# A change to a kernel

A Trainium2 kernel in raw Bass. Each change is traced through the code before it is run; then its result is given, and at the end why.

## The inputs

From the reference program:

~~~python
kernel_name = 'mk_gnn_preln_d4_gnn_r32_7e534f'
~~~

The reference program's inputs, by name, type and shape:

~~~text
x: float32 [3125, 128]
src: int32 [50000]
dst: int32 [50000]
edge_attr_32: float32 [50000, 32]
edge_attr_64: float32 [50000, 64]
edge_type_5: int32 [50000]
node_type_3: int32 [3125]
L0_gnn_We: float32 [3, 64, 128]
L0_gnn_be: float32 [3, 128]
L0_gnn_W1: float32 [3, 128, 128]
L0_gnn_b1: float32 [3, 128]
L0_gnn_W2: float32 [3, 128, 128]
L0_gnn_b2: float32 [3, 128]
L0_gnn_gamma: float32 [3, 128]
L0_gnn_beta: float32 [3, 128]
L1_gnn_WQ: float32 [5, 128, 128]
L1_gnn_WK: float32 [5, 128, 128]
L1_gnn_WV: float32 [5, 128, 128]
L1_gnn_a_vec: float32 [256]
L2_gnn_W_Q: float32 [3, 8, 16, 16]
L2_gnn_W_K: float32 [3, 8, 16, 16]
L2_gnn_W_V: float32 [3, 8, 16, 16]
L2_gnn_W_edge: float32 [5, 8, 16, 16]
L2_gnn_mu: float32 [8, 5]
L2_gnn_W_out: float32 [128, 128]
L2_gnn_b_out: float32 [128]
L2_gnn_ln1_g: float32 [128]
L2_gnn_ln1_b: float32 [128]
L2_gnn_W1: float32 [128, 512]
L2_gnn_b1: float32 [512]
L2_gnn_W2: float32 [512, 128]
L2_gnn_b2: float32 [128]
L2_gnn_ln2_g: float32 [128]
L2_gnn_ln2_b: float32 [128]
L3_gnn_W1: float32 [128, 288]
L3_gnn_b1: float32 [128]
L3_gnn_W2: float32 [128, 128]
L3_gnn_b2: float32 [128]
L3_gnn_Wu: float32 [128, 128]
L3_gnn_bu: float32 [128]
L3_gnn_gamma: float32 [128]
L3_gnn_beta: float32 [128]
~~~

## The kernel

This version passes the check below. Parts that the changes do not touch are left out, as marked.

~~~python
from contextlib import ExitStack
import numpy as np
import concourse.bass as bass
from concourse import mybir
F32 = mybir.dt.float32
I32 = mybir.dt.int32
BF16 = mybir.dt.bfloat16
U8 = mybir.dt.uint8
ALU = mybir.AluOpType
ACT = mybir.ActivationFunctionType
DVE, PE = mybir.EngineType.DVE, mybir.EngineType.PE
AX = mybir.AxisListType.X
P = 128
N, E, D = 3125, 50000, 128
NBLK = (N + P - 1) // P
NPAD = NBLK * P
LASTROWS = N - (NBLK - 1) * P
EA, EB = 64, 32
NREL, NTYPE, NHEAD = 5, 3, 8
HD = D // NHEAD
FF = 4 * D
EP, EC = 125, 400
B = 4
NT = -(-((E + NBLK * (P - 1)) // P) // (2 * B)) * 2 * B
NB = NT // B
# ... lines 26 to 41 left out
GRP = (NBLK + 3) // 4
NA = 18
# ... lines 44 to 46 left out
def build(nc, a, out):
    ctx = ExitStack()
    with ctx:
# ... lines 50 to 63 left out
        tab3 = dram("table_msg", [NPAD, D])
        ident = sb("ident", [P, P])
        iota_n = sb("iota_n", [P, P])
        ones = sb("ones", [P, P])
        tri = sb("tri", [P, P])
# ... lines 69 to 73 left out
        score = sb("score", [P, NT * NHEAD])
        X = sb("X", [P, NBLK, D])
        HA = sb("HA", [P, NBLK * (D + W2N)])
        H, AG = HA[:, 0:NPAD].rearrange("p (b d) -> p b d", b=NBLK), HA[:, NPAD:NBLK * (D + W2N)]
# ... lines 78 to 89 left out
        oh = sb("oh", [P, 4, B, P])
# ... lines 91 to 93 left out
        ear = sb("ear", [P, 2, B * P])
        small = sb("small", [P, 4, 64])
        small2 = sb("small2", [P, 4, 64])
        small3 = sb("small3", [P, 4, 64])
        small4 = sb("small4", [P, 4, 64])
        gm = sb("gm", [P, 4, B, 10])
        rz = sb("rz", [B * NHEAD, 4, P])
        sf = sb("sf", [B * NHEAD, 2, P])
        stat = sb("stat", [P, 4, 32])
        lnst = sb("lnst", [P, NBLK, 6])
        pcol = sb("pcol", [P, 2])
        wt = sb("wt", [P, 1300])
        bc = sb("bc", [P, 4, D])
        col = sb("col", [P, 16])
        b2row = sb("b2row", [1, D])
        ps = ctx.enter_context(nc.psum_tensor("ps", [P, 8, 512], F32))
        aren = arena[:, :]
        T = [aren[:, i * NPAD:(i + 1) * NPAD] for i in range(5)]
# ... lines 112 to 114 left out
        pn_full, pn_free = sem("node_psum_full"), sem("node_psum_free")
        ln_var, ln_std = sem("variance_ready"), sem("deviation_ready")
        w_in = sem("weights_in")
        t_out = sem("table_out")
# ... lines 119 to 123 left out
        rank_sem, trs_sem = sem("places_chain"), sem("tr_score_chain")
        bn_done = sem("feature_statistics")
# ... lines 126 to 132 stand in the diff
        rel_in = [sem(f"rel_values_in{h}") for h in range(4)]
        rel_out = [sem(f"rel_values_out{h}") for h in range(4)]
# ... lines 135 to 138 left out
        weight_set, vt_ps = sem("att_weight_set"), sem("value_rows_in_psum")
# ... lines 140 to 149 stand in the diff
            def to(self, stage):
                upto = STAGES.index(stage) + 1
                assert upto > self.n, stage
                while self.n < upto:
                    self.n += 1
                    self.eng.drain()
                    self.eng.sem_inc(joined, 1)
                    self.eng.wait_ge(joined, 5 * self.n)
# ... lines 158 to 201 left out
        def run(eng, stages, of=0, head=0):
            deep = max(lag for lag, _ in stages)
            lead = max(head, -(-deep // 4) + 1)
            def turn(r, s):
                parts = [body(t) for lag, body in stages for t in [Batch(r, s, of).back(lag)] if t.real()]
                parts = [part for part in parts if part is not None]
                while parts:
                    parts = [part for part in parts if next(part, "ended") != "ended"]
# ... lines 210 to 244 left out
        qp = Sems("mp", "onehot", "onehotT", "node", "added", "relu", "sums", "acc", gath=True, ea=True)
# ... lines 246 to 255 left out
        fin = sem("result_out")
# ... lines 257 to 277 left out
        agg3 = AG[:, 0:NBLK * (D + 1)].rearrange("p (b w) -> p b w", b=NBLK)
# ... lines 279 to 303 left out
        psf = ps[:, :, :].rearrange("p b c -> p (b c)")
        relsum = psf[:, 0:NPAD].rearrange("p (b d) -> p b d", b=NBLK)
        T3 = [t.rearrange("p (b d) -> p b d", b=NBLK) for t in T]
# ... lines 307 to 316 left out
        flat_ring, flat_msg = (v[:, :, :, :].rearrange("p a b d -> p (a b d)") for v in (ring, msg))
# ... lines 318 to 320 left out
        NP = [T[3 + i // 2][:, i % 2 * (NPAD // 2):(i % 2 + 1) * (NPAD // 2)].bitcast(BF16).rearrange("p (b d) -> p b d", b=NBLK) for i in range(3)]
        n_rest = T3[4][:, NBLK - 4:NBLK, :]
        NED = T[2][0:GT, 0:NG4 * (P + 1)].rearrange("p (g s) -> p g s", g=NG4)
        RSD = T[2][0:GT, 1024:1024 + NG4 * P].rearrange("p (g s) -> p g s", g=NG4)
        kwb = aren[:, NPAD + 1024:NPAD + 1024 + 8 * NREL * D].rearrange("p (s j c) -> p s j c", s=2, j=4)
# ... lines 326 to 332 stand in the diff
        sum_at = 0
        hid_at, out_at, back_at, xt_at = ([GRP + l * (2 * NG + 2 * GRP) + o for l in range(3)] for o in (0, NG, 2 * NG, 2 * NG + GRP))
        hid_done, scaled_act, xt_done = ([GRP + l * (NG + NA + GRP) + o for l in range(3)] for o in (0, NG, NG + NA))
        FULL0, FREE0 = xt_at[2] + GRP, xt_done[2]
# ... lines 337 to 344 left out
        def group_blocks(z):
            return range(4 * z, min(NBLK, 4 * z + 4))
# ... lines 347 to 350 left out
        def table_counts():
            full, free, made = {}, {}, {}
            f, a, d = FULL0, hs_act + NA, hs_dve + NBLK - NA
            for i in range(GRP + 2):
# ... lines 355 to 363 left out
                if i >= 2:
                    for b in group_blocks(i - 2):
                        f, a = f + 1, a + 1
                        full["e", b], free["e", b] = f, a
                    f, d = f + 1, d + 1
# ... lines 369 to 374 stand in the diff
                eng.wait_ge(cent, hs_dve + n - NA)
        def out_block(b):
            return ps[:, b // 4, b % 4 * D:b % 4 * D + D]
        def turned_group(z):
            return slice(z * 512, min(NPAD, z * 512 + 512)), min(512, NPAD - z * 512)
        HID_BANK, OUT_BANK = (7, 0, 1, 2), (3, 4, 5, 6)
        def blocks_scaled(eng, n, l):
            eng.wait_ge(pn_free, scaled_act[l] + min(n, NA))
# ... lines 383 to 386 left out
        def per_feature(v):
            return v.unsqueeze(1).to_broadcast([P, NBLK, D])
        block = ctx.enter_context(nc.Block())
        @block.sync
        def _(sp):
            join = Join(sp)
            w = [0]
            def load(dst, src, **how):
                w[0] += 16
                sp.dma_start(dst, src, **how).then_inc(w_in, 16)
            def landed():
                sp.wait_ge(w_in, w[0])
            def rowbc(q, src):
                load(bc[:, q, :], src.rearrange("(a d) -> a d", a=1).to_broadcast([P, D]))
            def column(j, src):
                load(col[:, j:j + 1], src.rearrange("(d a) -> d a", a=1))
            def table(tab, src, n):
                sp.dma_start(tab.rearrange("(b p) d -> p b d", p=P), src).then_inc(t_out, 16)
                sp.wait_ge(t_out, 16 * n)
# ... lines 406 to 499 left out
            sp.wait_ge(dve_made, gm_set)
            for h in range(NHEAD):
                s = slice(h * HD, (h + 1) * HD)
                load(WQV[s, :, h * HD:(h + 1) * HD], a["L2_gnn_W_Q"][:, h].rearrange("t d f -> d t f"))
                load(WQV[s, :, D + h * HD:D + (h + 1) * HD], a["L2_gnn_W_V"][:, h].rearrange("t d f -> d t f"))
                load(WKb[s, :, s], a["L2_gnn_W_K"][:, h].rearrange("t d f -> d t f"))
            for h in range(NHEAD):
                s = slice(h * HD, (h + 1) * HD)
# ... lines 508 to 513 stand in the diff
            t2b = tab2.rearrange("(b p r) (w d) -> b p r w d", p=P, r=NREL, w=2)
            for z in range(GRP + 1):
                if z < GRP:
                    for b in group_blocks(z):
                        sp.wait_ge(pn_free, free["qv", b // 2])
                        sp.dma_start(t2b[b][:, :, 1, :], T3[4][:, b, :].unsqueeze(1).to_broadcast([P, NREL, D])).then_inc(t_out, 16)
                if z:
                    for b in group_blocks(z - 1):
                        sp.wait_ge(pn_free, free["e", b])
                        sp.wait_ge(cent, made["e4", z - 1])
                        sp.dma_start(t2b[b][:, :, 0, :], kwb[:, (z - 1) % 2, b % 4, :].rearrange("p (r d) -> p r d", r=NREL)).then_inc(keys_out[(z - 1) % 2], 16)
            sp.wait_ge(keys_out[0], 16 * 13)
# ... lines 526 to 531 stand in the diff
                sp.dma_start(rz[:, k % 4], resets[k * B:(k + 1) * B].rearrange("t h s -> (t h) s")).then_inc(resets_in[k % 4], 16)
            for k in range(4):
                resets_of(k)
            for k in range(NB):
# ... lines 536 to 542 left out
            join.to("tr_zero")
            for k in range(NB):
                sp.wait_ge(values_out[k % 4], 16 * (k // 4 + 1))
# ... lines 546 to 591 stand in the diff
            pool.memset(ones[:, :], 1.0).then_inc(cst, 1)
            pool.iota(idx5[:, 0:NT], pattern=[[1, NT]], base=0, channel_multiplier=0).then_inc(cst, 1)
            pool.memset(ident[:, :], 0.0).then_inc(cst, 1)
            pool.memset(T[2][:, 0:2 * SC * REC], 0.0).then_inc(cst, 1)
            pool.iota(slotr[:, :, :], pattern=[[SC * P, 2], [P, SC]], base=NT * P, channel_multiplier=1).then_inc(cst, 1)
            pool.memset(tri[:, :], 1.0).then_inc(cst, 1)
            pool.memset(fillb, 0.0).then_inc(cst2, 1)
            pool.wait_ge(cst2, 1)
            pool.memset(fillb[:, :, EA + EB + 1:EA + EB + 2], -1.0).then_inc(cst2, 1)
# ... lines 601 to 644 left out
            for k in range(NB):
# ... lines 646 to 648 left out
                for j in range(B):
# ... lines 650 to 658 stand in the diff
            ch = Chain(dve, dve_ch)
            V = nc.vector
            norms = [0]
            def tt(o, x, y, op):
                return V.tensor_tensor(o, x, y, op)
            def norm(src, dst, relu=False, gb=False):
                for _ in norm_parts(src, dst, relu, gb):
                    pass
            def norm_parts(src, dst, relu=False, gb=False):
# ... lines 668 to 671 left out
                mean, var, gap = (stat[:, q, 0:NBLK] for q in (0, 1, 2))
# ... lines 673 to 870 left out
            def feature_sums():
                dve.wait_ge(bn_done, NBLK * (norms[0] + 1))
                m0, v0, m1, v1 = (lnst[:, :, c] for c in (1, 2, 4, 5))
                mean, var, gap = (stat[:, q, 0:NBLK] for q in (0, 1, 2))
                ch(tt(mean, m0, m1, ALU.add))
                ch(tt(gap, m0, m1, ALU.subtract))
                ch(tt(var, v0, v1, ALU.add))
                ch(tt(gap, gap, gap, ALU.mult))
                ch(V.scalar_tensor_tensor(var, gap, D / 4, var, ALU.mult, ALU.add))
                ch(V.tensor_scalar(var, var, 1.0 / D, LN_EPS, ALU.mult, ALU.add))
                norms[0] += 1
                dve.sem_inc(ln_var, 1)
                ch(V.tensor_scalar(mean, mean, 0.5, None, ALU.mult))
            def inverse_deviation():
                dve.wait_ge(ln_std, norms[0])
                ch(V.reciprocal(stat[:, 3, 0:NBLK], stat[:, 2, 0:NBLK]))
                dve.sem_inc(rstd_set, 1)
# ... lines 888 to 954 left out
            def split(parts, src, rest):
                ch(V.tensor_copy(parts[0], src))
                ch(tt(rest, src, parts[0], ALU.subtract))
                ch(V.tensor_copy(parts[1], rest))
                ch(tt(parts[2], rest, parts[1], ALU.subtract))
# ... lines 960 to 1109 left out
            for z in range(GRP):
                at, n = turned_group(z)
                dve.wait_ge(pn_free, FREE0 + z + 1)
                V.scalar_tensor_tensor(Xf[:, at], ps[:, z, 0:n], 0.0, Xf[:, at], ALU.max, ALU.add).then_inc(cent, 1)
            for z in range(GRP + 1):
                if z < GRP:
                    at, n = turned_group(z)
# ... lines 1117 to 1131 left out
            for i in range(GRP + 2):
                if i < GRP:
                    at, n = turned_group(i)
# ... lines 1135 to 1137 left out
                    for t in range(NTYPE):
                        V.scalar_tensor_tensor(MXT[:, i % 2, t, 0:n], TROW[:, at], float(t), ps[:, i % 2, 0:n], ALU.is_equal, ALU.mult).then_inc(cent, 1)
                z = i - 2
                if z >= 0:
                    b0, nz = 4 * z, len(group_blocks(z))
                    dve.wait_ge(pn_free, free["qv", group_units(z)[-1]])
                    split([v[:, b0:b0 + nz, :] for v in QB], Qn[:, b0:b0 + nz, :], q_rest[:, 0:nz, :])
                    dve.wait_ge(pn_full, full["e4", z])
                    if z >= 2:
# ... lines 1147 to 1152 stand in the diff
                dve.wait_ge(resets_in[t.s4], t.u * 16 + 16)
                if t.late(2):
                    dve.wait_ge(qm["back"], t.n - 1)
                V.tensor_tensor_scan(sf[:, t.h, :], rz[:, t.s4, :], ps[0:B * NHEAD, 4 + t.h, 0:P], 0.0, ALU.add, ALU.max).then_inc(qm["scanned"], 1)
            def end_onehots(t):
                if t.late(4):
                    dve.wait_ge(qm["sums"], t.n - 3)
                tt(oh[:, t.s4], iota_n[:, :].unsqueeze(1).to_broadcast([P, B, P]),
                   dl_end[:, bass.ds(t.k * B, B)].unsqueeze(2).to_broadcast([P, B, P]), ALU.is_equal).then_inc(qm["onehot"], 1)
# ... lines 1162 to 1183 left out
            def acc_pair(q, agg, w):
                def body(t):
                    dve.wait_ge(q["sums"], t.n + 1)
# ... lines 1187 to 1192 stand in the diff
                s = small3[:, t.s4, 0:B * NHEAD]
# ... lines 1194 to 1196 left out
                dve.wait_ge(qm["node"], t.k + 1)
# ... lines 1198 to 1218 left out
            def tr_logit(t):
# ... lines 1220 to 1232 left out
                dve.sem_inc(qt["logits"], 1)
            def tr_message(t):
                dve.wait_ge(qt["exp"], t.n + 1)
                dve.wait_ge(values_in[t.s4], t.u * 16 + 16)
                tt(msg[:, t.s4, :, 0:D].rearrange("p j (g d) -> p j g d", g=NHEAD),
# ... lines 1238 to 1278 stand in the diff
                if t.late(2):
                    dve.wait_ge(qp["node"], t.n - 1)
                V.tensor_scalar(oN[:, t.h], nrow[:, t.h], iota_p, None, ALU.is_equal).then_inc(qp["onehotT"], 1)
            def mp_add(t):
                dve.wait_ge(qp.gath[t.s4], t.u * (16 * B) + 16 * B)
                dve.wait_ge(qp["node"], t.n + 1)
                if t.late(2):
                    dve.wait_ge(qp["relu"], t.n - 1)
# ... lines 1287 to 1297 stand in the diff
            A = nc.scalar
            pn = [0]
            norms = [0]
            def evac(dst, func, bias=0.0, n=1, width=None):
                act.wait_ge(pn_full, FULL1 + pn[0] + 1)
                src = ps[:, 2 * (pn[0] % 2), 0:width]
                A.activation(dst, src, func, bias=bias).then_inc(pn_free, 1)
                pn[0] += 1
            def turned(dst):
                for g in range((NBLK + 3) // 4):
                    n = min(4, NBLK - 4 * g) * P
                    evac(dst[:, g * 512:g * 512 + n], ACT.Copy, width=n)
                act.wait_ge(pn_free, FREE1 + pn[0])
            def product(dst, func, bias):
                for g in range(NG):
                    evac(dst[:, g * G:(g + 1) * G], func, bias, width=G)
                act.wait_ge(pn_free, FREE1 + pn[0])
            def root():
                norms[0] += 1
                act.wait_ge(ln_var, norms[0])
                A.activation(stat[:, 2, 0:NBLK], stat[:, 1, 0:NBLK], ACT.Sqrt).then_inc(ln_std, 1)
# ... lines 1319 to 1323 left out
            def relu(q):
# ... lines 1325 to 1481 left out
            def tr_exp(t):
# ... lines 1483 to 1485 left out
                A.activation(msg[:, t.s4, :, D:W2N], small3[:, t.s4, 0:B * NHEAD].rearrange("p (j g) -> p j g", j=B), ACT.Exp).then_inc(qt["exp"], 1)
            def tr_rows_in(t):
                if t.late(4):
                    act.wait_ge(qt["onehotT"], t.n - 3)
# ... lines 1490 to 1544 stand in the diff
            M = nc.tensor
            pn = [0]
            def group():
                if pn[0] >= 2:
                    pe.wait_ge(pn_free, FREE1 + pn[0] - 1)
                pn[0] += 1
                return 2 * ((pn[0] - 1) % 2)
            def turn(src, cols=None):
                for g in range((NBLK + 3) // 4):
                    s = group()
                    for j in range(min(4, NBLK - 4 * g)):
                        o = ps[:, s, j * P:(j + 1) * P] if cols is None else ps[0:1, s, j * P:(j + 1) * P]
                        ins = M.transpose(o, src(4 * g + j), ident[:, :])
                    ins.then_inc(pn_full, 1)
            def turn_all(t):
                turn(lambda b: t[:, b, :])
            def product(*terms):
                for g in range(NG):
                    s = group()
                    for n, (w, x) in enumerate(terms):
                        ins = M.matmul(ps[:, s, 0:G], w, x[:, g * G:(g + 1) * G], start=(n == 0), stop=(n == len(terms) - 1))
                    ins.then_inc(pn_full, 1)
            def turned_back(t):
                turn(lambda b: t[:, b * P:(b + 1) * P])
# ... lines 1569 to 1893 left out
            run(pe, [(6, tr_into), (3, tr_lookups)])
# ... lines 1895 to 1932 stand in the diff
                if t.late(2):
                    pe.wait_ge(qp["added"], t.n - 1)
# ... lines 1935 to 1956 stand in the diff
        "L2_gnn_W_Q", "L2_gnn_W_K", "L2_gnn_W_V", "L2_gnn_W_edge", "L2_gnn_mu", "L2_gnn_W_out", "L2_gnn_b_out",
        "L2_gnn_ln1_g", "L2_gnn_ln1_b", "L2_gnn_W1", "L2_gnn_b1", "L2_gnn_W2", "L2_gnn_b2", "L2_gnn_ln2_g", "L2_gnn_ln2_b",
        "L3_gnn_b1", "L3_gnn_b2", "L3_gnn_bu", "L3_gnn_gamma", "L3_gnn_beta"]
_TURNED = {"WKT": ("L1_gnn_WK", (0, 2, 1)), "WQT": ("L1_gnn_WQ", (0, 2, 1)), "W3T": ("L3_gnn_W1", (1, 0)),
# ... lines 1961 to 1976 left out
~~~

## The check

Each version is built for the chip and then run in the instruction-level simulator with its race detector on. The run must end, and the outputs must be finite and agree with the reference within bounds. A version can fail by a data race, a semaphore race, a deadlock, NaN or inf, wrong values, a read of memory that it has not written, or a refusal by the build. The simulator fills memory that was never written with NaN and refuses most reads of bytes that still belong to an earlier tile.

## Change 1, to the kernel above

~~~diff
--- before.py
+++ after.py
@@ -126,7 +126,7 @@
         outs_set, cent, rstd_set = sem("layer_out_set"), sem("node_rows_set"), sem("inverse_deviation_set")
         resets_in = [sem(f"reset_rows_in{h}") for h in range(4)]
         dve_made, pe_made, act_made = sem("dve_made"), sem("pe_made"), sem("act_made")
-        (x_padded, h_ready, slot_fields, ends_set, ends_taken, relv_set, kq_set, sc_set, seg_in, seg_set, gm_set, comb_in, mr_set, node_parts) = range(1, 15)
+        (x_padded, h_ready, slot_fields, ends_set, ends_taken, relv_set, kq_set, sc_set, seg_in, seg_set, gm_set, comb_in, mr_set, mw_cleared, kron_cleared, node_parts) = range(1, 17)
         (rows_turned, ends_turned, relv_ps, kq_ps, sc_turned, seg_back, rel_sums, tr_sums) = range(1, 9)
         (dst_rows, src_rows, key_rows, ends_copied, seg_exp, comb_exp) = range(1, 7)
         rowsd_out = sem("slot_rows_out")
@@ -140,10 +140,7 @@
         nt_ps, nt_free = sem("node_terms_in_psum"), sem("node_terms_taken")
         STAGES = (["slots", "records"]
                   + ["rel_vectors", "tr_values"]
-                  + ["tr_zero", "trB", "tr_mean", "tr_meanT", "tr_mixT", "tr_mix", "tr_norm1", "tr_norm1T",
-                     "tr_hiddenT", "tr_ffT", "tr_ff", "tr_out"]
-                  + ["mp_weights", "mp_T", "mp_node", "mp_table", "mp", "mp_sumT", "mp_msgT", "mp_updT", "mp_upd",
-                     "mp_out"])
+                  + ["tr_zero"])
         class Join:
             def __init__(self, eng):
                 self.eng, self.n = eng, 0
@@ -326,7 +323,16 @@
         kvring = aren[:, NPAD:NPAD + 4 * B * 2 * D].rearrange("p (s j w) -> p s j w", s=4, j=B)
         MXP = T[3][:, 0:NBLK * 3 * NHEAD // 2].bitcast(BF16).rearrange("p (b i g) -> p b i g", b=NBLK, i=3)
         mx_rest = T[3][:, 2 * NPAD // 4:2 * NPAD // 4 + NBLK * NHEAD].rearrange("p (b g) -> p b g", b=NBLK)
-        densum = psf[:, NPAD:NPAD + NBLK * NHEAD].rearrange("p (b g) -> p b g", b=NBLK)
+        Hf = HA[:, 0:NPAD]
+        W_out, W_1, W_2 = wt[:, 0:D], wt[:, D:D + FF], wt[:, D + FF:D + 2 * FF]
+        bout_row, ln2b_row = wt[:, D + 2 * FF:2 * D + 2 * FF], tri[:, :]
+        MW = T[4][:, 1600:1600 + 5 * D]
+        mp_rows = T[4][:, 1600 + 5 * D:1600 + 8 * D].rearrange("p (q d) -> p q d", q=3)
+        W_c = MW[:, 3 * D:4 * D]
+        W2m, b2c, b2wide = flat_msg[:, 0:D], flat_msg[0:NBLK, D:2 * D], small2[:, 3, 0:NBLK]
+        KR = score[0:33, 0:NPAD]
+        DG = gm[:, :, :, :].rearrange("p a b c -> p (a b c)")[0:33, 0:P]
+        hidden = [v[:, 0:2048].rearrange("p (c n) -> p c n", c=4) for v in (oh[:, :, :, :].rearrange("p a b d -> p (a b d)"), flat_ring)]
         in_w = {}
         def layer(l):
             return 3 * D * (l % 2), 2 * (l % 2), 2 * (l % 2)
@@ -369,6 +375,64 @@
                     full["e4", i - 2], made["e4", i - 2] = f, d
             return full, free, made, f, a, d
         full, free, made, FULL1, FREE1, DVE1 = table_counts()
+        def tail_counts():
+            full, free, made = {}, {}, {}
+            f, a, d = FULL1, FREE1, DVE1
+            for i in range(GRP + 1):
+                if i < GRP:
+                    f, a, d = f + 1, a + 1, d + 1
+                    full["mean", i], free["mean", i], made["mean", i] = f, a, d
+                if i:
+                    f += 1
+                    full["mix", i - 1] = f
+            full["w2"], free["w2"], full["wc"], free["wc"] = f + 1, a + 1, f + 2, a + 2
+            f, a = f + 2, a + 2
+            free["s1"], made["mixed"], made["c1"], made["s1"] = a, d, d + GRP, d + GRP + NBLK
+            a, d = a + NA, d + GRP + 2 * NBLK - NA
+            made["h"], made["y"] = d, d + GRP
+            d += 2 * GRP
+            for i in range(GRP + 2):
+                if i < GRP:
+                    f, a = f + 1, a + 1
+                    full["ht", i], free["ht", i] = f, a
+                if 0 <= i - 1 < GRP:
+                    for c in range(4):
+                        f, a = f + 1, a + 1
+                        full["hid", i - 1, c], free["hid", i - 1, c] = f, a
+                if i >= 2:
+                    f += 1
+                    full["ff", i - 2] = f
+            free["s2"], made["c2"], made["x2"], made["c3"], made["s3"] = a, d, d + NBLK, d + NBLK + GRP, d + 2 * NBLK + GRP
+            a, d = a + NBLK, d + 3 * NBLK + GRP - NA
+            free["s3"], made["node"] = a, d
+            a, d = a + NA, d + GRP
+            for i in range(GRP + 1):
+                if i < GRP:
+                    f, a = f + 1, a + 1
+                    full["xt", i], free["xt", i] = f, a
+                if i:
+                    f, a = f + 2, a + 1
+                    full["tab", i - 1], free["tab", i - 1], full["node", i - 1] = f - 1, a, f
+            f, a = f + 1, a + 1
+            full["deg"], free["deg"] = f, a
+            for i in range(GRP + 1):
+                if i < GRP:
+                    f, a = f + 1, a + 1
+                    full["at", i], free["at", i] = f, a
+                if i:
+                    f += 1
+                    full["upd", i - 1] = f
+            free["s4"], made["upd"], made["c4"], made["out"] = a, d, d + GRP, d + GRP + NBLK
+            return full, free, made
+        tfull, tfree, tmade = tail_counts()
+        def mean_bank(z):
+            return 7 if z == 0 else z - 1
+        def by_group(z, buf):
+            return buf[:, 4 * z:4 * z + len(group_blocks(z)), :]
+        def scaled_upto(eng, n, which):
+            eng.wait_ge(pn_free, tfree[which] + min(n, NA))
+            if n > NA:
+                eng.wait_ge(cent, tmade[which] + n - NA)
         def h_scaled(eng, n):
             eng.wait_ge(pn_free, hs_act + min(n, NA))
             if n > NA:
@@ -508,6 +572,8 @@
                 load(WEb[s, :, s], a["L2_gnn_W_edge"][:, h].rearrange("t d f -> d t f"))
             load(muv, a["L2_gnn_mu"].rearrange("h r -> (h r)").rearrange("(a c) -> a c", a=1).to_broadcast([P, NHEAD * NREL]))
             sp.wait_ge(dve_made, mr_set)
+            load(bout_row, a["L2_gnn_b_out"].rearrange("(a d) -> a d", a=1).to_broadcast([P, D]))
+            load(ln2b_row, a["L2_gnn_ln2_b"].rearrange("(a d) -> a d", a=1).to_broadcast([P, D]))
             load(types, a["node_type_3"].rearrange("(a n) -> a n", a=1).to_broadcast([P, N]))
             in_w["tr"] = w[0]
             landed()
@@ -526,6 +592,24 @@
             sp.wait_ge(keys_out[1], 16 * 12)
             sp.wait_ge(t_out, 16 * (7 + NBLK))
             join.to("tr_values")
+            load(W_out, a["L2_gnn_W_out"])
+            load(W_1, a["L2_gnn_W1"])
+            load(W_2.rearrange("p (c n) -> p c n", c=4), a["L2_gnn_W2"].rearrange("(c p) n -> p c n", p=P))
+            for c in range(4):
+                column(1 + c, a["L2_gnn_b1"][c * P:(c + 1) * P])
+            column(5, a["L2_gnn_ln1_b"])
+            column(6, a["L3_gnn_b2"])
+            for q, v in enumerate((a["L2_gnn_ln1_g"], a["L2_gnn_ln1_b"], a["L2_gnn_b2"], a["L2_gnn_ln2_g"])):
+                rowbc(q, v)
+            load(MW[:, D:2 * D], a["W3T"][0:D, :])
+            load(MW[:, 2 * D:3 * D], a["W3T"][D:2 * D, :])
+            load(MW[:, 3 * D:4 * D], a["W32T"])
+            load(MW[:, 4 * D:5 * D], a["WuT"])
+            for q, v in enumerate((a["L3_gnn_gamma"], a["L3_gnn_beta"], a["L3_gnn_b1"])):
+                load(mp_rows[:, q, :], v.rearrange("(a d) -> a d", a=1).to_broadcast([P, D]))
+            sp.wait_ge(dve_made, mw_cleared)
+            load(MW[0:EB, 0:D], a["W3T"][2 * D:2 * D + EB, :])
+            in_w["tail"] = w[0]
             def resets_of(k):
                 if k >= 4:
                     sp.wait_ge(qm["scanned"], k - 3)
@@ -546,46 +630,26 @@
                 if k >= 4:
                     sp.wait_ge(qt["messages"], k - 3)
                 sp.dma_start(ring[:, k % 4, :, 0:D], vals[k].rearrange("p (j d) -> p j d", j=B)).then_inc(values_in[k % 4], 16)
-            join.to("trB")
-            load(wt[:, 0:D], a["L2_gnn_W_out"])
-            load(wt[:, D:D + FF], a["L2_gnn_W1"])
-            load(wt[:, D + FF:D + 2 * FF].rearrange("p (c n) -> p c n", c=4), a["L2_gnn_W2"].rearrange("(c p) n -> p c n", p=P))
-            column(0, a["L2_gnn_b_out"])
-            for c in range(4):
-                column(1 + c, a["L2_gnn_b1"][c * P:(c + 1) * P])
-            column(5, a["L2_gnn_b2"])
-            rowbc(0, a["L2_gnn_ln1_g"])
-            rowbc(1, a["L2_gnn_ln1_b"])
             landed()
-            join.to("tr_norm1")
-            rowbc(0, a["L2_gnn_ln2_g"])
-            rowbc(1, a["L2_gnn_ln2_b"])
-            landed()
-            join.to("tr_out")
-            load(wt[0:EB, 0:D], a["W3T"][2 * D:2 * D + EB, :])
-            load(wt[:, D:2 * D], a["W3T"][0:D, :])
-            load(wt[:, 2 * D:3 * D], a["W3T"][D:2 * D, :])
-            load(wt[:, 3 * D:4 * D], a["W32T"])
-            load(wt[:, 4 * D:5 * D], a["WuT"])
-            column(0, a["L3_gnn_bu"])
-            load(b2row[:, :], a["L3_gnn_b2"].rearrange("(a d) -> a d", a=1))
-            rowbc(0, a["L3_gnn_gamma"])
-            rowbc(1, a["L3_gnn_beta"])
-            rowbc(2, a["L3_gnn_b1"])
-            landed()
-            join.to("mp_node")
-            table(tab3, T3[1], 8 + NBLK)
-            join.to("mp_table")
+            sp.wait_ge(dve_made, kron_cleared)
+            load(KR[32:33, :].rearrange("p (b d) -> p b d", b=NBLK), a["L3_gnn_bu"].rearrange("(a c d) -> a c d", a=1, c=1).to_broadcast([1, NBLK, D]))
+            in_w["kron"] = w[0]
+            t3v = tab3.rearrange("(b p) d -> p b d", p=P)
+            for z in range(GRP):
+                sp.wait_ge(pn_free, tfree["tab", z])
+                sp.dma_start(by_group(z, t3v), by_group(z, T3[0])).then_inc(t_out, 16)
             def attrs3(t):
                 if t.late(2):
                     sp.wait_ge(qp["node"], t.n - 1)
                 sp.dma_start(ear[0:EB, t.h, :], eat[bass.ds(t.k, 1), EA:EAB, :].rearrange("a p c -> p (a c)")).then_inc(qp.ea[t.h], 16)
             run(sp, [(0, attrs3)])
-            join.to("mp_out")
             ov = out[0:(NBLK - 1) * P, :].rearrange("(b p) d -> p b d", p=P)
-            sp.dma_start(ov, X[:, 0:NBLK - 1, :]).then_inc(fin, 16)
+            for z0, z1 in ((0, 3), (3, 5), (5, 6)):
+                sp.wait_ge(cent, tmade["out"] + z1)
+                sp.dma_start(ov[:, 4 * z0:4 * z1, :], X[:, 4 * z0:4 * z1, :]).then_inc(fin, 16)
+            sp.wait_ge(cent, tmade["out"] + GRP)
             sp.dma_start(out[(NBLK - 1) * P:N, :], X[0:LASTROWS, NBLK - 1, :]).then_inc(fin, 16)
-            sp.wait_ge(fin, 32)
+            sp.wait_ge(fin, 64)
         @block.gpsimd
         def _(pool):
             join = Join(pool)
@@ -650,9 +714,9 @@
                     pool.indirect_dma_start(
                         out=kvring[:, k % 4, j, :], out_offset=None, in_=tab2[:, :],
                         in_offset=bass.IndirectOffsetOnAxis(ap=idx5[:, k * B + j:k * B + j + 1], axis=0)).then_inc(qm.gath[k % 4], 16)
-            join.to("mp_table")
+            join.to("tr_zero")
+            pool.wait_ge(t_out, 16 * (7 + NBLK + GRP))
             gathers(qp, "added", tab3, D, idx1)
-            join.to("mp_out")
         @block.vector
         def _(dve):
             join = Join(dve)
@@ -1147,6 +1211,8 @@
                         dve.wait_ge(keys_out[z % 2], 16 * 4 * (z // 2))
                     V.tensor_copy(kwb[:, z % 2, 0:nz, 4 * D:], ps[:, 7, 0:nz * D].rearrange("p (j d) -> p j d", j=nz)).then_inc(cent, 1)
             dve.wait_ge(cent, DVE1)
+            ch(tt(H[:, :, :], H[:, :, :], per_feature(bout_row), ALU.add))
+            ch(tt(X[:, :, :], X[:, :, :], per_feature(ln2b_row), ALU.add))
             ch_acc = Steps(dve, qm["ch_acc"], 2)
             def scan_max(t):
                 dve.wait_ge(qm["rows"], t.n + 1)
@@ -1187,6 +1253,8 @@
                     yield from accumulate(q, t, into(agg, w), lambda j: ps[:, 4 + 2 * t.h + j // 2, (j % 2) * 256:(j % 2) * 256 + w])
                 return body
             join.to("tr_values")
+            ch(V.memset(MW[:, 0:D], 0.0))
+            dve.sem_inc(dve_made, 1)
             ch_tr = Steps(dve, trs_sem, 3)
             def tr_score(t):
                 ch_tr.start(t.k)
@@ -1238,41 +1306,82 @@
                    ring[:, t.s4, :, 0:D].rearrange("p j (g d) -> p j g d", g=NHEAD),
                    msg[:, t.s4, :, D:W2N].unsqueeze(3).to_broadcast([P, B, NHEAD, HD]), ALU.mult).then_inc(qt["messages"], 1)
             run(dve, [(5, tr_message), (4, onehots(qt["onehot"], qt["sums"], oh)), (3, tr_logit), (2, tr_dst_onehots)])
+            dve.wait_ge(w_in, in_w["tail"])
+            ch(V.tensor_scalar(b2wide, ones[:, 0:NBLK], col[:, 6:7], None, ALU.mult))
+            ch(tt(bc[:, 2, :], bc[:, 2, :], bc[:, 1, :], ALU.add))
             dve.wait_ge(pe_made, tr_sums)
-            den = densum
-            rden = T[4][:, 0:NBLK * NHEAD].rearrange("p (b g) -> p b g", b=NBLK)
-            ch(V.tensor_scalar(rden, den, 1e-10, None, ALU.add))
+            rden = T[4][:, 0:NBLK * NHEAD]
+            ch(V.tensor_scalar(rden, psf[:, NPAD:NPAD + NBLK * NHEAD], 1e-10, None, ALU.add))
             ch(V.reciprocal(rden, rden))
-            for g in range(NHEAD):
-                s = slice(g * HD, (g + 1) * HD)
-                ch(tt(T3[0][:, :, s], relsum[:, :, s], rden[:, :, g:g + 1].to_broadcast([P, NBLK, HD]), ALU.mult))
-            join.to("trB")
-            join.to("tr_mix")
-            ch(tt(T3[2], T3[3], H[:, :, :], ALU.add))
-            norm(T3[2], T3[0], gb=True)
-            join.to("tr_norm1")
-            join.to("tr_ff")
-            ch(tt(T3[3], T3[3], T3[0], ALU.add))
-            norm(T3[3], T3[1], gb=True)
-            ch(tt(X[:, :, :], X[:, :, :], T3[1], ALU.add))
-            norm(X[:, :, :], H[:, :, :], relu=True)
+            for z in range(GRP):
+                at, n = turned_group(z)
+                h0, nh = 4 * z * NHEAD, len(group_blocks(z)) * NHEAD
+                tt(T[2][:, at].rearrange("p (g d) -> p g d", d=HD), ps[:, z, 0:n].rearrange("p (g d) -> p g d", d=HD),
+                   rden[:, h0:h0 + nh].unsqueeze(2).to_broadcast([P, nh, HD]), ALU.mult).then_inc(cent, 1)
+            def rows_plus(which, ready, at_count, dst, src, bank):
+                for z in range(GRP + 1):
+                    if z < GRP:
+                        at, n = turned_group(z)
+                        dve.wait_ge(pn_full, tfull[ready, z])
+                        which(dst[:, at], src[:, at], ps[:, bank(z), 0:n]).then_inc(cent, 1)
+                    if z:
+                        dve.wait_ge(cent, at_count + z)
+                        for b in group_blocks(z - 1):
+                            V.bn_stats(lnst[:, b, :], dst[:, b * D:(b + 1) * D]).then_inc(bn_done, 1)
+                feature_sums()
+            def centre(src, gamma):
+                for b in range(NBLK):
+                    V.scalar_tensor_tensor(T3[0][:, b, :], src[:, b, :], stat[:, 0, b:b + 1], gamma, ALU.subtract, ALU.mult).then_inc(cent, 1)
+                    if b == 5:
+                        inverse_deviation()
+            def plus(o, x, y):
+                return tt(o, x, y, ALU.add)
+            rows_plus(plus, "mix", tmade["mixed"], T[3], Hf, mean_bank)
+            centre(T3[3], bc[:, 0, :])
+            for b in range(NA, NBLK):
+                dve.wait_ge(cent, tmade["c1"] + b + 1)
+                V.tensor_scalar(T3[0][:, b, :], T3[0][:, b, :], stat[:, 3, b:b + 1], None, ALU.mult).then_inc(cent, 1)
+            for z in range(GRP):
+                scaled_upto(dve, min(NBLK, 4 * z + 4), "s1")
+                n = len(group_blocks(z))
+                tt(by_group(z, T3[2]), by_group(z, T3[0]), bc[:, 2, :].unsqueeze(1).to_broadcast([P, n, D]), ALU.add).then_inc(cent, 1)
+            ch(V.memset(KR, 0.0))
+            dve.sem_inc(dve_made, 1)
+            dve.wait_ge(pn_free, tfree["wc"])
+            ch(tt(KR[0:NBLK, :].rearrange("p (b d) -> p b d", b=NBLK), ident[0:NBLK, 0:NBLK].unsqueeze(2).to_broadcast([NBLK, NBLK, D]),
+                  b2c.unsqueeze(1).to_broadcast([NBLK, NBLK, D]), ALU.mult))
+            ch(V.memset(DG, 1.0))
+            ch(V.memset(ear[:, :, :], 0.0))
             ch(V.memset(AG[:, :], 0.0))
             ch(V.memset(msg[:, :, :, D:D + 1], 1.0))
-            ch(V.memset(wt[:, 0:D], 0.0))
-            ch(V.memset(ear[:, :, :], 0.0))
-            join.to("tr_out")
-            join.to("mp_T")
-            for g in range((NBLK + 3) // 4):
-                n = min(4, NBLK - 4 * g)
-                dve.wait_ge(nt_ps, g + 1)
-                tt(T3[2][:, 4 * g:4 * g + n, :], ps[:, 4 + g % 2, 0:n * P].rearrange("p (b d) -> p b d", b=n),
-                   bc[:, 2, :].unsqueeze(1).to_broadcast([P, n, D]), ALU.add).then_inc(nt_free, 1)
-            dve.wait_ge(nt_free, (NBLK + 3) // 4)
-            join.to("mp_table")
-            for b0 in range(0, NBLK, 4):
-                n = min(4, NBLK - b0)
-                split([v[:, b0:b0 + n, :] for v in NP], T3[2][:, b0:b0 + n, :], n_rest[:, 0:n, :])
+            rows_plus(plus, "ff", tmade["y"], T[3], T[2], lambda z: 6 + z % 2)
+            centre(T3[3], bc[:, 3, :])
+            for z in range(GRP + 1):
+                if z < GRP:
+                    dve.wait_ge(pn_free, tfree["s2"] + min(NBLK, 4 * z + 4))
+                    tt(by_group(z, X), by_group(z, X), by_group(z, T3[0]), ALU.add).then_inc(cent, 1)
+                if z:
+                    dve.wait_ge(cent, tmade["x2"] + z)
+                    for b in group_blocks(z - 1):
+                        V.bn_stats(lnst[:, b, :], X[:, b, :]).then_inc(bn_done, 1)
+            feature_sums()
+            for b in range(NBLK):
+                V.tensor_scalar(H[:, b, :], X[:, b, :], stat[:, 0, b:b + 1], 0.0, ALU.subtract, ALU.max).then_inc(cent, 1)
+                if b == 5:
+                    inverse_deviation()
+            for b in range(NA, NBLK):
+                dve.wait_ge(cent, tmade["c3"] + b + 1)
+                V.tensor_scalar(H[:, b, :], H[:, b, :], stat[:, 3, b:b + 1], None, ALU.mult).then_inc(cent, 1)
+            for z in range(GRP):
+                at, n = turned_group(z)
+                nz = len(group_blocks(z))
+                dve.wait_ge(pn_full, tfull["node", z])
+                tt(by_group(z, T3[2]), ps[:, 4 + z % 2, 0:n].rearrange("p (b d) -> p b d", b=nz),
+                   mp_rows[:, 2, :].unsqueeze(1).to_broadcast([P, nz, D]), ALU.add).then_inc(cent, 1)
+                dve.wait_ge(cent, tmade["node"] + z + 1)
+                split([by_group(z, v) for v in NP], by_group(z, T3[2]), n_rest[:, 0:nz, :])
             dve.sem_inc(dve_made, 1)
+            ch(tt(X[:, :, :], X[:, :, :], per_feature(mp_rows[:, 1, :]), ALU.add))
             def mp_dst_onehots(t):
                 t3 = Batch(t.r, t.s, 3)
                 dve.wait_ge(drin[t.s4], t3.u * 16 + 16)
@@ -1287,11 +1396,13 @@
                 tt(mraw[:, t.h], ps[:, 2 + t.h, :].rearrange("p (j d) -> p j d", j=B), ring[:, t.s4, :, 0:D], ALU.add).then_inc(qp["added"], 1)
             run(dve, [(5, acc_pair(qp, agg3, D + 1)), (3, mp_add), (1, mp_dst_onehots), (1, onehots(qp["onehot"], qp["sums"], oh))])
             dve.wait_ge(qp["acc"], NB * B)
-            join.to("mp_upd")
-            ch(tt(T3[3], T3[2], H[:, :, :], ALU.add))
-            norm(T3[3], T3[0], gb=True)
-            ch(tt(X[:, :, :], X[:, :, :], T3[0], ALU.add))
-            join.to("mp_out")
+            def relu_plus(o, x, y):
+                return V.scalar_tensor_tensor(o, y, 0.0, x, ALU.max, ALU.add)
+            rows_plus(relu_plus, "upd", tmade["upd"], T[3], Hf, lambda z: 2 + z % 2)
+            centre(T3[3], mp_rows[:, 0, :])
+            for z in range(GRP):
+                dve.wait_ge(pn_free, tfree["s4"] + min(NBLK, 4 * z + 4))
+                tt(by_group(z, X), by_group(z, X), by_group(z, T3[0]), ALU.add).then_inc(cent, 1)
         @block.scalar
         def _(act):
             join = Join(act)
@@ -1490,55 +1601,57 @@
                 act.dma_start(drow[:, t.s4], slotrow[1:2, bass.ds(t.k * B, B), :].rearrange("w t s -> w (t s)")
                               .to_broadcast([P, B * P])).then_inc(drin[t.s4], 16)
             run(act, [(0, tr_rows_in), (4, tr_exp)])
-            join.to("tr_mean")
-            turned(T[1])
-            join.to("tr_meanT")
-            product(T[2], ACT.Identity, col[:, 0:1])
-            join.to("tr_mixT")
-            turned(T[3])
-            join.to("tr_mix")
-            root()
-            join.to("tr_norm1")
-            turned(T[1])
-            join.to("tr_norm1T")
-            hid = [T[2], T[3], T[4], AG[:, 0:NPAD]]
-            for c in range(4):
-                product(hid[c], ACT.Gelu, col[:, 1 + c:2 + c])
-            join.to("tr_hiddenT")
-            product(T[1], ACT.Identity, col[:, 5:6])
-            join.to("tr_ffT")
-            turned(T[3])
-            join.to("tr_ff")
-            root()
-            root()
-            join.to("mp_weights")
-            turned(T[0])
-            join.to("mp_T")
-            turned(T[1])
-            join.to("mp_table")
+            act.wait_ge(w_in, in_w["tail"])
+            for z in range(GRP):
+                at, n = turned_group(z)
+                act.wait_ge(pn_full, tfull["mean", z])
+                A.activation(T[1][:, at], ps[:, mean_bank(z), 0:n], ACT.Copy).then_inc(pn_free, 1)
+            act.wait_ge(pn_full, tfull["w2"])
+            A.activation(W2m, ps[:, 6, 0:D], ACT.Copy).then_inc(pn_free, 1)
+            act.wait_ge(pn_full, tfull["wc"])
+            A.activation(W_c, ps[:, 6, D:2 * D], ACT.Copy)
+            A.activation(b2c, ps[0:NBLK, 6, 2 * D:3 * D], ACT.Copy).then_inc(pn_free, 1)
+            def scale(buf, count, upto):
+                root()
+                act.wait_ge(rstd_set, norms[0] - 1)
+                for b in range(upto):
+                    act.wait_ge(cent, count + b + 1)
+                    A.activation(buf[:, b, :], buf[:, b, :], ACT.Copy, scale=stat[:, 3, b:b + 1]).then_inc(pn_free, 1)
+            scale(T3[0], tmade["c1"], NA)
+            for i in range(GRP + 1):
+                if i < GRP:
+                    at, n = turned_group(i)
+                    act.wait_ge(pn_full, tfull["ht", i])
+                    A.activation(T[1][:, at], ps[:, i % 2, 0:n], ACT.Identity, bias=col[:, 5:6]).then_inc(pn_free, 1)
+                if i:
+                    at, n = turned_group(i - 1)
+                    for c in range(4):
+                        act.wait_ge(pn_full, tfull["hid", i - 1, c])
+                        A.activation(hidden[(i - 1) % 2][:, c, 0:n], ps[:, 2 + c, 0:n], ACT.Gelu, bias=col[:, 1 + c:2 + c]).then_inc(pn_free, 1)
+            scale(T3[0], tmade["c2"], NBLK)
+            scale(H, tmade["c3"], NA)
+            for i in range(GRP + 1):
+                if i < GRP:
+                    at, n = turned_group(i)
+                    act.wait_ge(pn_full, tfull["xt", i])
+                    A.activation(T[1][:, at], ps[:, i % 2, 0:n], ACT.Copy).then_inc(pn_free, 1)
+                if i:
+                    at, n = turned_group(i - 1)
+                    act.wait_ge(pn_full, tfull["tab", i - 1])
+                    A.activation(T[0][:, at], ps[:, 2 + (i - 1) % 2, 0:n], ACT.Copy).then_inc(pn_free, 1)
             def mp_rows_in(t):
                 if t.late(2):
                     act.wait_ge(qp["onehotT"], t.n - 1)
                 act.dma_start(nrow[:, t.h], slotrow[1:2, bass.ds(t.k * B, B), :].rearrange("w t s -> w (t s)")
                               .to_broadcast([P, B * P])).then_inc(drin[t.s4], 16)
             run(act, [(0, mp_rows_in), (4, relu(qp))])
-            join.to("mp")
-            turned(T[3])
-            for g in range((NBLK + 3) // 4):
-                n = min(4, NBLK - 4 * g) * P
-                act.wait_ge(pn_full, FULL1 + pn[0] + 1)
-                A.activation(T[4][0:1, g * 512:g * 512 + n], ps[0:1, 2 * (pn[0] % 2), 0:n], ACT.Copy).then_inc(pn_free, 1)
-                pn[0] += 1
-            act.wait_ge(pn_free, FREE1 + pn[0])
-            join.to("mp_sumT")
-            product(T[0], ACT.Copy, 0.0)
-            join.to("mp_msgT")
-            product(T[1], ACT.Relu, col[:, 0:1])
-            join.to("mp_updT")
-            turned(T[2])
-            join.to("mp_upd")
-            root()
-            join.to("mp_out")
+            act.wait_ge(pn_full, tfull["deg"])
+            A.activation(DG[0:NBLK, :], ps[0:NBLK, 7, 0:P], ACT.Copy).then_inc(pn_free, 1)
+            for z in range(GRP):
+                at, n = turned_group(z)
+                act.wait_ge(pn_full, tfull["at", z])
+                A.activation(T[1][:, at], ps[:, z % 2, 0:n], ACT.Copy).then_inc(pn_free, 1)
+            scale(T3[0], tmade["c4"], NBLK)
         @block.tensor
         def _(pe):
             join = Join(pe)
@@ -1895,38 +2008,68 @@
             for z in range(7):
                 ins = M.matmul(ps[:, z, :], zero_b, any_b, start=False, stop=True)
             ins.then_inc(pe_made, 1)
-            join.to("tr_mean")
-            turn_all(T3[0])
-            join.to("tr_meanT")
-            product((wt[:, 0:D], T[1]))
-            join.to("tr_mixT")
-            turned_back(T[2])
-            join.to("tr_norm1")
-            turn_all(T3[0])
-            join.to("tr_norm1T")
-            for c in range(4):
-                product((wt[:, D + c * D:D + (c + 1) * D], T[1]))
-            join.to("tr_hiddenT")
-            hid = [T[2], T[3], T[4], AG[:, 0:NPAD]]
-            product(*[(wt[:, D + FF + c * D:D + FF + (c + 1) * D], hid[c]) for c in range(4)])
-            join.to("tr_ffT")
-            turned_back(T[1])
-            join.to("mp_weights")
-            turn_all(H)
-            join.to("mp_T")
-            for g in range((NBLK + 3) // 4):
-                s, n = group(), min(4, NBLK - 4 * g)
-                for j in range(n):
-                    hb = T[0][:, (4 * g + j) * P:(4 * g + j + 1) * P]
-                    ins = M.matmul(ps[:, s, j * P:(j + 1) * P], hb, wt[:, D:2 * D], start=True, stop=True)
-                ins.then_inc(pn_full, 1)
-                if g >= 2:
-                    pe.wait_ge(nt_free, g - 1)
-                for j in range(n):
-                    hb = T[0][:, (4 * g + j) * P:(4 * g + j + 1) * P]
-                    ins = M.matmul(ps[:, 4 + g % 2, j * P:(j + 1) * P], hb, wt[:, 2 * D:3 * D], start=True, stop=True)
-                ins.then_inc(nt_ps, 1)
-            join.to("mp_table")
+            pe.wait_ge(w_in, in_w["tail"])
+            for i in range(GRP + 1):
+                if i < GRP:
+                    pe.wait_ge(cent, tmade["mean", i])
+                    for b in group_blocks(i):
+                        ins = M.transpose(ps[:, mean_bank(i), (b % 4) * P:(b % 4) * P + P], T3[2][:, b, :], ident[:, :])
+                    ins.then_inc(pn_full, 1)
+                if i:
+                    z = i - 1
+                    pe.wait_ge(pn_free, tfree["mean", z])
+                    for b in group_blocks(z):
+                        ins = M.matmul(ps[:, mean_bank(z), (b % 4) * D:(b % 4) * D + D], T[1][:, b * P:(b + 1) * P], W_out, start=True, stop=True)
+                    ins.then_inc(pn_full, 1)
+            M.transpose(ps[:, 6, 0:D], MW[:, 3 * D:4 * D], ident[:, :]).then_inc(pn_full, 1)
+            pe.wait_ge(pn_free, tfree["w2"])
+            M.matmul(ps[:, 6, D:2 * D], W2m, MW[:, 4 * D:5 * D], start=True, stop=True)
+            M.matmul(ps[0:NBLK, 6, 2 * D:3 * D], b2wide, MW[:, 4 * D:5 * D], start=True, stop=True).then_inc(pn_full, 1)
+            for i in range(GRP + 2):
+                if i < GRP:
+                    scaled_upto(pe, min(NBLK, 4 * i + 4), "s1")
+                    if i >= 2:
+                        pe.wait_ge(pn_free, tfree["ht", i - 2])
+                    for b in group_blocks(i):
+                        ins = M.transpose(ps[:, i % 2, (b % 4) * P:(b % 4) * P + P], T3[0][:, b, :], ident[:, :])
+                    ins.then_inc(pn_full, 1)
+                z = i - 1
+                if 0 <= z < GRP:
+                    at, n = turned_group(z)
+                    pe.wait_ge(pn_free, tfree["ht", z])
+                    for c in range(4):
+                        if z:
+                            pe.wait_ge(pn_free, tfree["hid", z - 1, c])
+                        M.matmul(ps[:, 2 + c, 0:n], W_1[:, c * D:(c + 1) * D], T[1][:, at], start=True, stop=True).then_inc(pn_full, 1)
+                z = i - 2
+                if z >= 0:
+                    pe.wait_ge(pn_free, tfree["hid", z, 3])
+                    if z >= 2:
+                        pe.wait_ge(cent, tmade["y"] + z - 1)
+                    for b in group_blocks(z):
+                        o = (b % 4) * D
+                        for c in range(4):
+                            ins = M.matmul(ps[:, 6 + z % 2, o:o + D], hidden[z % 2][:, c, o:o + P], W_2[:, c * D:(c + 1) * D],
+                                           start=(c == 0), stop=(c == 3))
+                    ins.then_inc(pn_full, 1)
+            for i in range(GRP + 1):
+                if i < GRP:
+                    scaled_upto(pe, min(NBLK, 4 * i + 4), "s3")
+                    if i >= 2:
+                        pe.wait_ge(pn_free, tfree["xt", i - 2])
+                    for b in group_blocks(i):
+                        ins = M.transpose(ps[:, i % 2, (b % 4) * P:(b % 4) * P + P], H[:, b, :], ident[:, :])
+                    ins.then_inc(pn_full, 1)
+                if i:
+                    z = i - 1
+                    pe.wait_ge(pn_free, tfree["xt", z])
+                    if z >= 2:
+                        pe.wait_ge(pn_free, tfree["tab", z - 2])
+                        pe.wait_ge(cent, tmade["node"] + z - 1)
+                    for w, bank in ((1, 2 + z % 2), (2, 4 + z % 2)):
+                        for b in group_blocks(z):
+                            ins = M.matmul(ps[:, bank, (b % 4) * D:(b % 4) * D + D], T[1][:, b * P:(b + 1) * P], MW[:, w * D:(w + 1) * D], start=True, stop=True)
+                        ins.then_inc(pn_full, 1)
             def nd_mp(t):
                 pe.wait_ge(qp["onehotT"], t.n + 1)
                 pe.wait_ge(qp.ea[t.h], t.i * 16 + 16)
@@ -1935,22 +2078,32 @@
                 blocks = blocks_of(pe, PE, t)
                 for j in range(B):
                     o = ps[:, 2 + t.h, j * P:(j + 1) * P]
-                    M.matmul(o, ear[:, t.h, j * P:(j + 1) * P], wt[:, 0:D], start=True, stop=False)
+                    M.matmul(o, ear[:, t.h, j * P:(j + 1) * P], MW[:, 0:D], start=True, stop=False)
                     for i in range(3):
                         ins = M.matmul(o, oN[:, t.h, j * P:(j + 1) * P], rows_at(NP[i], D)(blocks[j]), start=False, stop=(i == 2))
                 ins.then_inc(qp["node"], 1)
             pe.wait_ge(dve_made, node_parts)
             run(pe, [(4, sums(qp, D + 1, pair(D + 1))), (2, nd_mp)])
-            join.to("mp")
-            turn(lambda b: agg3[:, b, 0:D])
-            turn(lambda b: agg3[:, b, D:D + 1], cols=1)
-            join.to("mp_sumT")
-            product((wt[:, 3 * D:4 * D], T[3]), (b2row[0:1, :], T[4][0:1]))
-            join.to("mp_msgT")
-            product((wt[:, 4 * D:5 * D], T[0]))
-            join.to("mp_updT")
-            turned_back(T[1])
-            join.to("mp_out")
+            pe.wait_ge(qp["acc"], NB * B)
+            pe.wait_ge(w_in, in_w["kron"])
+            M.transpose(ps[0:NBLK, 7, 0:P], agg3[:, :, D], ident[:, :]).then_inc(pn_full, 1)
+            for i in range(GRP + 1):
+                if i < GRP:
+                    if i >= 2:
+                        pe.wait_ge(pn_free, tfree["at", i - 2])
+                    for b in group_blocks(i):
+                        ins = M.transpose(ps[:, i % 2, (b % 4) * P:(b % 4) * P + P], agg3[:, b, 0:D], ident[:, :])
+                    ins.then_inc(pn_full, 1)
+                if i:
+                    z = i - 1
+                    pe.wait_ge(pn_free, tfree["at", z])
+                    if z >= 2:
+                        pe.wait_ge(cent, tmade["upd"] + z - 1)
+                    for b in group_blocks(z):
+                        o = ps[:, 2 + z % 2, (b % 4) * D:(b % 4) * D + D]
+                        M.matmul(o, DG, KR[:, b * D:(b + 1) * D], start=True, stop=False)
+                        ins = M.matmul(o, T[1][:, b * P:(b + 1) * P], W_c, start=False, stop=True)
+                    ins.then_inc(pn_full, 1)
 _INS = ["x", "src", "dst", "edge_attr_32", "edge_attr_64", "edge_type_5", "node_type_3",
         "L0_gnn_We", "L0_gnn_be", "L0_gnn_W1", "L0_gnn_b1", "L0_gnn_W2", "L0_gnn_b2", "L0_gnn_gamma", "L0_gnn_beta",
         "L1_gnn_WV", "L1_gnn_a_vec",
~~~

### Trace

1. The hunks, in order.
- `dve_made` gains `mw_cleared`=14 and `kron_cleared`=15; `node_parts` becomes 16.
- `STAGES` ends at "tr_zero"; every later all-engine join goes.
- New views `W_out`, `W_1`, `W_2`, `bout_row` (`wt`), `ln2b_row` (`tri`), `MW`, `mp_rows` (`T[4]`), `W2m`, `b2c` (`msg`), `b2wide` (`small2`), `KR` (`score`), `DG` (`gm`), `hidden` (`oh`, `ring`).
- `tail_counts` gives targets on `pn_full`, `pn_free`, `cent`; `mean_bank`, `scaled_upto`.
- SP: two row loads on `w_in` after `mr_set`; tail loads after "tr_values"; `KR` row load; `tab3` stored by group on `t_out`; four output stores on `fin`.
- Pool: `gathers` behind `t_out`.
- DVE: bias adds to `H`, `X`; `MW` memset; new tail on `cent`, `bn_done`.
- ACT and PE: new pipelined tail over PSUM banks 0 to 7.

2. Sizes. NBLK=25, NPAD=3200, GRP=7, NA=18; group 6 holds one block. `bout_row` ends at 128+1024+128=1280 of 1300. `MW` is `T[4]` 1600..2240, `mp_rows` 2240..2624, `n_rest` starts at 21·128=2688, `NP[2]` is 0..1600: no overlap. `DG` needs 128 of 160 columns. NT=416, so `score` has 3328 columns for `KR`'s 3200. `hidden[0]` takes exactly 4·4·128=2048.

3. Which increments meet the waits on `w_in`? Counting from w0, the value after "tr_values": 3 weights, 6 columns, 4 rows, 4 `MW` parts, 3 rows, then `MW[0:EB, 0:D]`: 21 loads, `in_w["tail"]`=w0+336. DVE, ACT and PE wait for that value. The next load, `KR[32:33]`, follows `landed()`, so both `in_w["tail"]` and `in_w["kron"]` are full totals. The Trainium skill (DMA: Bandwidth & Descriptors) warns that a partial count on a shared semaphore proves nothing; these counts are complete. `bout_row` and `ln2b_row` precede `in_w["tr"] = w[0]`, but the DVE wait on that value lies in lines left out.

4. `dve_made` order: the memset increment after "tr_values" is 14, the one after `V.memset(KR, 0.0)` is 15, the one after the splits is 16. SP meets 14 before its `MW` load and 15 before the `KR` load, matching the names. The body of `Chain` is left out.

5. Do the mean/mix banks collide? DVE's loop over z reads bank z; `rden` read bank 6 before it. PE transposes group i into `mean_bank(i)` after `tmade["mean", i]`=DVE1+i+1: group 0 into bank 7, group 1 into bank 0 after DVE has finished z=0 and z=1, group 6 into bank 5. The mix matmul reuses that bank after `tfree["mean", z]`. PE order mean0, mean1, mix0, …, mean6, mix5, mix6 equals the counting order. Bank 6 for "w2" follows `tmade["mean", 6]`; ACT copies `W2m`, PE waits `tfree["w2"]`, ACT waits `tfull["wc"]`. `W_c` overwrites `W32T` only after its transpose.

6. Who writes each new name before its first read? `W2m`, `b2c` sit in `msg`, last read by PE's tr sums, which precede "w2" on PE. `b2c` is read by DVE behind `tfree["wc"]`, and that read precedes `memset(msg[..., D:D+1])` on DVE. `b2wide` is written by a chained DVE op ahead of the `cent` increments PE waits on. `KR` rows 0..32 are cleared, rows 0..24 filled by DVE, row 32 by the DMA after 15: disjoint partitions. `DG` is set to 1.0, rows 0..24 replaced after `tfull["deg"]`.

7. Counts on `cent` from DVE1: 7 means, 7 mixes (`mixed`=7), 25 centres (`c1`=14), 7 scalings (`s1`=39), 7 adds (`h`=46), `y`=53, `c2`=60, `x2`=85, `c3`=92, `s3`=117, `node`=124, `upd`=131, `c4`=138, `out`=163, final 170. The emitted increments agree at each point. On `pn_free` from FREE1: 7, w2=8, wc=9, 18 scalings, 35 for ht and hid, `s2`=62, `s3`=87, 14 for xt and tab, deg=120, at to 127, `s4`=127. ACT's order ht0, ht1, hid0×4, …, ht6, hid5, hid6 fits. Only DVE increments `cent`, only ACT `pn_free`, only PE `pn_full`, so no wait has two sources.

8. Does the `T3[2]` add `T3[0] + bc[:, 2]` see scaled rows? z=4 waits `pn_free`≥9+18 and `cent`≥39+2; z=6 waits 39+7=46, DVE's own last scaling. PE's ht transposes carry the same `scaled_upto`. `stat[:, 2]` is rewritten by the next `feature_sums` only after `inverse_deviation` waited on `ln_std`. `stat[:, 3]` is rewritten in the c2 centre after DVE's waits on all 18 ACT scalings; in norm 3 after `tfree["s2"]`+25; in norm 4 after `tfull["node", z]`, which follows `scaled_upto(..., "s3")`.

9. Feed-forward banks. hid uses 2+c behind `tfree["hid", z-1, c]`; ff uses 6+z%2 behind `tmade["y"]`+z−1, for z=2 value 54, DVE's read of group 0. Bank 6's `b2c` copy precedes every hid increment. Can ACT overwrite `hidden[0]` for group 2 while ff0 reads it? PE order at i=2 is ht2, hid1, ff0; hid2 comes at i=3, and `tfull["hid", 2, 0]` is counted after ff0. The Trainium skill (PSUM — Partial Sum Buffer) states matmuls complete in program order, which closes it.

10. Does the `tab3` store race? ACT writes `T[0]` group z−1 after `tfull["tab"]`, downstream of "s3" scalings and therefore of DVE's `X += T3[0]` reads. SP stores after `tfree["tab", z]`; Pool waits 16·(7+25+7)=624, the full total. The c4 centre rewrites `T3[0]` after `qp["acc"]`, which depends on gathers behind that wait. Banks 4, 5 are reused behind `tmade["node"]`+z−1.

11. Neighbours of the mp loop. `ear` is cleared before the "ff" adds; SP's `attrs3` follows `tfree["tab", 6]`, far downstream. `oh` and `ring` are reused after ff6, which DVE waited on. ACT's last tab copy reads bank 2; `nd_mp` writes bank 2 after `qp.ea`, whose DMA follows `tfree["tab", 6]`. The `nrow` view and `blocks_of` are left out.

12. Last stage. Bank 7 for "deg" and banks 0, 1 for "at" follow `qp["acc"]`; upd uses 2+z%2 behind `tmade["upd"]`+z−1, with `start=True` on the `DG` matmul of each block and its group closed before the next opens. `DG` is complete since deg=120 precedes `tfree["at", 0]`=121. Operands `DG`, `KR` span 33 partitions from 0. Stores wait 166, 168, 169, 170, covering blocks 0–11, 12–19, 20–23, 24; `fin`=64 is four DMAs.

13. Values. `W_c` = `W32T`ᵀ·`WuT`, and `DG`ᵀ·`KR` = deg·(b2·`WuT`)+bu, as the two removed products gave. `ln1_b` enters as column bias after the transpose and, with `b2`, in `bc[:, 2]`. `relu` before scaling is sound since the scale is positive. `ln2_b` and `beta` reach `X` once each, `beta` after the c3 reads of `X`. `act.wait_ge(rstd_set, norms[0] - 1)` depends on earlier `root()` calls that are left out.

14. No printed line shows an unmet count or an unordered pair. The riskiest new access is the DVE rewrite of `T3[0]` in the last `centre` against the `tab3` store, closed by `pool.wait_ge(t_out, 16 * (7 + NBLK + GRP))`. The remaining doubt lies in unseen aliases of `T[4]`, `wt` and `tri`, where a data race would come first. The forecast is a pass.

Verdict before the run: it passes the check (chance of passing: 62 in 100).

### Result

The version passed the check. It also gave the right result on a Trainium2 chip.

## Why change 1 passed

A near version deadlocked:

~~~text
DeadlockException: Deadlock detected!
simulate(): machine quiescent with 40 timeline(s) still parked — deadlock:
  core 0 I-1614: parked on SemWait { wait: SyncWait { sync_type: semaphore, id: 100, ant_name: Some("joined"), wait_mode: sem_ge_imm, wait_value: Some(25), wait_reg: None }, receive_overhead_ns: 0 }
  core 0 I-17635: parked on SemWait { wait: SyncWait { sync_type: semaphore, id: 100, ant_name: Some("joined"), wait_mode: sem_ge_imm, wait_value: Some(25), wait_reg: None }, receive_overhead_ns: 11 }
[cut]
~~~

From that version to this one:

~~~diff
--- before.py
+++ after.py
@@ -715,4 +715,5 @@
                         out=kvring[:, k % 4, j, :], out_offset=None, in_=tab2[:, :],
                         in_offset=bass.IndirectOffsetOnAxis(ap=idx5[:, k * B + j:k * B + j + 1], axis=0)).then_inc(qm.gath[k % 4], 16)
+            join.to("tr_zero")
             pool.wait_ge(t_out, 16 * (7 + NBLK + GRP))
             gathers(qp, "added", tab3, D, idx1)
~~~

The change removes every all-engine join after "tr_zero", so each engine still has to reach "tr_zero" through a `join.to` that remains. The code sets the rule: `Join.to` runs `sem_inc(joined, 1)` and `wait_ge(joined, 5 * self.n)` once per stage up to the named one, so all five engines must pass every stage. `STAGES` now has five names, and "tr_zero" is the fifth: its wait is `joined` ≥ 5·5 = 25.

On GpSimd the old `join.to("mp_table")` covered "tr_zero" on the way. The change replaces it with `join.to("tr_zero")` ahead of `pool.wait_ge(t_out, 16 * (7 + NBLK + GRP))`, and that line supplies the pool's share of the 25.

The near version lacks it. Its message shows timelines parked on "joined" with `wait_value: Some(25)`, I-1614 and I-17635 among them. The message does not name the engines; these are likely two of the engines that reached their own "tr_zero" join while the pool never incremented for it. The pool in turn likely sat on `t_out` ≥ 624, whose last seven stores SP issues only after its `join.to("tr_zero")`. That version was not run on a chip.

The trace in hindsight. Step 13 is false in the formula for `W_c`: `W2m` holds the transpose of `W32T`, and `M.matmul(ps[:, 6, D:2 * D], W2m, MW[:, 4 * D:5 * D], ...)` transposes its stationary operand again, so `W_c` = `W32T`·`WuT`, not `W32T`ᵀ·`WuT`. That is the product the two removed `product` calls applied, so the step's conclusion stands. The other steps hold, recounted. Steps 7 and 10 carried the forecast: the `cent` targets end at 170, `pn_free` reaches 127 at `s4`, and the pool waits for 16·39 = 624.

The trace missed the barrier count: step 1 lists the pool hunk as "`gathers` behind `t_out`" and no step tests `join.to("tr_zero")` against the wait for 25. Steps 3, 4, 11 and 13 rested on left-out lines (the wait on `in_w["tr"]`, `Chain`, `nrow`, the `rstd_set` count), as did step 6's last reader of `msg`. The pass settles these, and step 14's alias doubt, for the check's race detector.

To carry over. When a change shortens a list of counted barrier stages and deletes or retargets `join.to` calls, check that each of the five engines still reaches the last remaining stage, because a removed later join may have been the one that made that engine's increments for it.
